# A change to a kernel

A Trainium2 kernel in raw Bass. Each change is traced through the code before it is run; then its result is given, and at the end why.

## The inputs

The reference program's inputs, by name, type and shape:

~~~text
x: float32 [2, 256, 128]
ctx_1024: float32 [2, 512, 128]
mask_1x1xSxS2_ik1: int32 [1, 1, 256, 512]
L0_attn_Wq: float32 [128, 1024]
L0_attn_bq: float32 [1024]
L0_attn_Wk: float32 [128, 1024]
L0_attn_bk: float32 [1024]
L0_attn_Wv: float32 [128, 1024]
L0_attn_bv: float32 [1024]
L0_attn_Wo: float32 [1024, 128]
L0_attn_bo: float32 [128]
L0_xattn_Wq: float32 [128, 128]
L0_xattn_bq: float32 [128]
L0_xattn_Wk: float32 [128, 128]
L0_xattn_bk: float32 [128]
L0_xattn_Wv: float32 [128, 128]
L0_xattn_bv: float32 [128]
L0_xattn_Wo: float32 [128, 128]
L0_xattn_bo: float32 [128]
L0_ffn_gate_w: float32 [128, 8]
L0_ffn_w_gate: float32 [8, 128, 256]
L0_ffn_w_up: float32 [8, 128, 256]
L0_ffn_w_down: float32 [8, 256, 128]
L0_ffn_ws_gate: float32 [128, 256]
L0_ffn_ws_up: float32 [128, 256]
L0_ffn_ws_down: float32 [256, 128]
~~~

## The kernel

This version passes the check below. Parts that the changes do not touch are left out, as marked.

~~~python
from contextlib import ExitStack
import concourse.bass as bass
from concourse import mybir
F32 = mybir.dt.float32
BF16 = mybir.dt.bfloat16
F32R = mybir.dt.float32r
ALU = mybir.AluOpType
ACT = mybir.ActivationFunctionType
AX = mybir.AxisListType
P = 128
B, S, D = 2, 256, 128
C = S // P
NC_ = B * C
T = B * S
H1, HD1 = 16, 64
NP = H1 // 2
H2, HD2 = 16, 8
SK = 512
KC = SK // P
TK = B * SK
PARTS = 3
KSTACK = PARTS * PARTS * HD2
HG = 4
NG = H2 // HG
CW = P // HG
NE, FF = 8, 256
FC = FF // P
EPS = 1e-5
BIG_PARTS = ((0, 0), (0, 1), (1, 0))
MASKED = 1e30
BANK = 512
SCALE1 = 1.0 / 8.0
SCALE2 = float(HD2) ** -0.5
PT_SLOTS = 8
WARM_UP = 8
PT_BANK, O_BANK, MID_BANK = 4, 6, 7
N_SELF = B * NP
N_CROSS = B * H2
LAG_T, LAG_V = 2, 3
LAST_G = N_SELF + N_CROSS + LAG_T + 1
BETWEEN = {
# ... lines 42 to 67 left out
O_READY = {max(n for n in VALUES2 if (k, KC - 1) in VALUES2[n]) + 1: k for k in range(B * NG)}
SPLIT_N = 5
FFN_G, FFN_EARLY = N_SELF + N_CROSS + 1, 3
LAG_D = 2
N_FFN = B * (NE + 1)
FFN_BETWEEN = {
# ... lines 74 to 80 left out
    11: [("weights", 1, 0)],
}
WO1 = {p + LAG_V + 1: [(0, p)] for p in range(NP)}
for p in range(NP):
    WO1.setdefault(max(NP + p + LAG_V + 1, 14 + p // 2), []).append((1, p))
def items():
    out = [("ctx_t", 0, "act"), ("ctx_t", 1, "act"), ("kx", 0, "act"), ("x_t", 0, "dve"), ("kx", 1, "act")]
    for p in range(NP):
        if p == 2:
            out += [("vx", 0, "act"), ("vx", 1, "act")]
        out += [("q", p, "act"), ("k", p, "dve")]
    return out
ITEMS = items()
V_BANKS = (7, 4, 5, 6)
V_ITEMS = {g: [(c, half) for c in (2 * g, 2 * g + 1) for half in (0, 1)] for g in range(NC_ // 2)}
def evacuated(j):
    engine = ITEMS[j][2]
    return engine, sum(1 for x in ITEMS[:j + 1] if x[2] == engine)
def index_of(kind, which):
    return [x[:2] for x in ITEMS].index((kind, which))
def build(nc, a, out):
    with ExitStack() as ctx:
        def sb(name, shape, dt=F32):
            return ctx.enter_context(nc.sbuf_tensor(name, shape, dt))
        def retired(name, shape, dt=F32):
            with nc.sbuf_tensor(name, shape, dt) as t:
                return t
        def part_tiles(name, count):
            return [sb(f"{name}_parts{i}", [P, FF], F32R) for i in range(count)]
        def sem(name):
            return ctx.enter_context(nc.semaphore(name))
        ps = ctx.enter_context(nc.psum_tensor("ps", [P, 8, BANK], F32))
        ident = sb("ident", [P, P])
        x_in = sb("x_in", [P, NC_, D])
# ... lines 115 to 126 left out
        x_hat_t = sb("x_hat_t", [P, T])
# ... lines 128 to 131 left out
        wq1, wk1, wv1 = (w_in1[:, i, :] for i in range(3))
# ... lines 133 to 145 left out
        wv1_parts, xv_parts = v_parts[:, :, 0:H1 * HD1], v_parts[:, :, H1 * HD1:]
# ... lines 147 to 150 left out
        sum1 = sb("sum1", [P, 2, 2, C])
        rec1 = sb("rec1", [P, 2, 2, C])
        prob1 = sb("prob1", [P, 3, 2, C * S])
        prob1_t = sb("prob1_t", [P, 2, 2, C * S])
        prob1_flat = prob1[:, :, :, :].rearrange("p a r n -> p (a r n)")
        prob1_t_flat = prob1_t[:, :, :, :].rearrange("p a r n -> p (a r n)")
        k2_parts = prob1_flat[:, 0:PARTS * TK // 2].bitcast(BF16).rearrange("p (j t) -> p j t", j=PARTS)
        mask_in = prob1_t_flat[:, 0:C * SK].bitcast(mybir.dt.int32).rearrange("p (c k) -> p c k", c=C)
        ctx_in = prob1_t_flat[:, C * SK:C * SK + B * KC * D].rearrange("p (c d) -> p c d", d=D)
        context = retired("context", [P, 3, TK])
        wu = sb("wu", [P, NE + 1, FF])
        tiles += part_tiles("context", 3)
        ctx_t, k2_t, k2_rest = (context[:, i, :] for i in range(3))
        wq2 = sb("wq2", [P, D])
        wk2 = sb("wk2", [P, D])
        wv2 = sb("wv2", [P, D])
        wo2 = sb("wo2", [P, D])
        bv2 = sb("bv2", [P, H2, HD2])
        mask_add = sb("mask_add", [P, C, SK])
        q2_t = sb("q2_t", [P, S])
        q2_rest = sb("q2_rest", [P, S])
        q2_parts = sb("q2_parts", [P, PARTS, S], BF16)
        k2_stack = sb("k2_stack", [KSTACK, H2, TK], BF16)
        q2_stack = sb("q2_stack", [KSTACK, H2, T], BF16)
        v2 = sb("v2", [P, B * KC, H2, CW])
        low2 = sb("low2", [P, 2, C])
        o_raw = sb("o_raw", [P, S])
        rec2 = sb("rec2", [P, C, HG])
        o2 = sb("o2", [P, NC_, D])
        o2_t = sb("o2_t", [P, S])
        def attn_tile(t, i):
            return t[:, 2 * i:2 * i + 2, :].rearrange("p a n -> p (a n)")
# ... lines 183 to 207 left out
        rest = sb("rest", [P, NC_, NE])
        w_e = sb("w_e", [P, NC_, NE])
        col = sb("col", [P, 6, NC_])
        k2_dram = nc.dram_tensor("k2_dram", [PARTS, D, TK], BF16, kind="Internal").ap()
        q2_dram = nc.dram_tensor("q2_dram", [B, PARTS, D, S], BF16, kind="Internal").ap()
        d_x, d_wk2, d_wv2, d_wq2 = map(sem, ("d_x", "d_wk2", "d_wv2", "d_wq2"))
        d_ctx = [sem(f"d_ctx{b}") for b in range(B)]
        d_wq1, d_wk1, d_wv1, d_wo1 = map(sem, ("d_wq1", "d_wk1", "d_wv1", "d_wo1"))
        d_bias, d_mask, d_bo, d_wo2, d_ffn, d_wd = map(sem, ("d_bias", "d_mask", "d_bo", "d_wo2", "d_ffn", "d_wd"))
        d_kdram, d_kstack, d_out = map(sem, ("d_kdram", "d_kstack", "d_out"))
        d_qdram = [sem(f"d_qdram{b}") for b in range(B)]
        d_qstack = [sem(f"d_qstack{b}") for b in range(B)]
        s_const, s_ident = map(sem, ("s_const", "s_ident"))
        s_dve, s_pool = map(sem, ("s_dve", "s_pool"))
        s_v = sem("s_v")
        s_vev = {0: sem("s_vev_act"), 1: sem("s_vev_dve")}
        s_item = sem("s_item")
        s_ev = {"act": sem("s_ev_act"), "dve": sem("s_ev_dve")}
        s_bq = sem("s_bq")
        s_var, s_rstd, s_xhat, s_xhat_ps, s_xhat_t = map(sem, ("s_var", "s_rstd", "s_xhat", "s_xhat_ps", "s_xhat_t"))
        s_kparts, s_qparts, s_maskadd = map(sem, ("s_kparts", "s_qparts", "s_maskadd"))
        s_xbo, s_x1, s_x1bo, s_x2 = map(sem, ("s_xbo", "s_x1", "s_x1bo", "s_x2"))
        s_score1, s_low1, s_exp1, s_rec1, s_norm1 = map(sem, ("s_score1", "s_low1", "s_exp1", "s_rec1", "s_norm1"))
        s_turn1, s_pt1, s_pv1, s_o1 = map(sem, ("s_turn1", "s_pt1", "s_pv1", "s_o1"))
        s_wo, s_q2ps = map(sem, ("s_wo", "s_q2ps"))
        s_v2 = sem("s_v2")
        s_score2, s_low2, s_exp2 = map(sem, ("s_score2", "s_low2", "s_exp2"))
        s_turn2a, s_turn2b, s_pt2a, s_pt2b = map(sem, ("s_turn2a", "s_turn2b", "s_pt2a", "s_pt2b"))
        s_pv2, s_oraw, s_oturn, s_o2 = map(sem, ("s_pv2", "s_oraw", "s_oturn", "s_o2"))
        s_o2turn, s_o2t = map(sem, ("s_o2turn", "s_o2t"))
        s_vparts, s_wparts, s_xparts = map(sem, ("s_vparts", "s_wparts", "s_xparts"))
        s_logit, s_lshift, s_gexp, s_we = map(sem, ("s_logit", "s_lshift", "s_gexp", "s_we"))
        s_g, s_u, s_silu, s_hid, s_y, s_ypart, s_acc = map(sem, (
            "s_g", "s_u", "s_silu", "s_hid", "s_y", "s_ypart", "s_acc"))
        def chunks(ap):
            return ap.rearrange("b (c p) d -> p (b c) d", p=P)
        block = ctx.enter_context(nc.Block())
        @block.sync
        def _(sp):
            def load(dst, src, s):
                sp.dma_start(dst, src).then_inc(s, 16)
            load(x_in[:, :, :], chunks(a["x"]), d_x)
            for b in range(B):
                load(ctx_in[:, b * KC:(b + 1) * KC, :], chunks(a["ctx_1024"])[:, b * KC:(b + 1) * KC, :], d_ctx[b])
            load(wk2[:, :], a["L0_xattn_Wk"], d_wk2)
            load(wq1, a["L0_attn_Wq"], d_wq1)
            load(wk1, a["L0_attn_Wk"], d_wk1)
            load(wv2[:, :], a["L0_xattn_Wv"], d_wv2)
            load(wv1, a["L0_attn_Wv"], d_wv1)
            load(mask_in, a["mask_1x1xSxS2_ik1"].rearrange("a b (c p) k -> p (a b c) k", p=P), d_mask)
            load(wq2[:, :], a["L0_xattn_Wq"], d_wq2)
            load(wo1[:, :, :], a["L0_attn_Wo"].rearrange("(p r) n -> r p n", r=P), d_wo1)
            load(wo2[:, :], a["L0_xattn_Wo"], d_wo2)
            sp.wait_ge(s_kparts, 1)
            load(k2_dram.rearrange("j r t -> r j t"), k2_parts, d_kdram)
            sp.wait_ge(d_kdram, 16)
            for j in range(PARTS):
                for i in range(PARTS):
                    r = (j * PARTS + i) * HD2
                    load(k2_stack[r:r + HD2, :, :], k2_dram[j].rearrange("(d h) t -> d h t", d=HD2), d_kstack)
            sp.wait_ge(s_v, NC_ * 2)
            load(wg[:, 0:NE, :], a["L0_ffn_w_gate"].rearrange("e d f -> d e f"), d_ffn)
            load(wu[:, 0:NE, :], a["L0_ffn_w_up"].rearrange("e d f -> d e f"), d_ffn)
            load(wg[:, NE, :], a["L0_ffn_ws_gate"], d_ffn)
            load(wu[:, NE, :], a["L0_ffn_ws_up"], d_ffn)
            load(gate_w[:, :], a["L0_ffn_gate_w"], d_ffn)
            for b in range(B):
                sp.wait_ge(s_qparts, b + 1)
                load(q2_dram[b].rearrange("i r t -> r i t"), q2_parts[:, :, :], d_qdram[b])
                sp.wait_ge(d_qdram[b], 16)
                for j in range(PARTS):
                    r = j * PARTS * HD2
                    load(q2_stack[r:r + PARTS * HD2, :, b * S:(b + 1) * S],
                         q2_dram[b].rearrange("i (d h) t -> (i d) h t", d=HD2), d_qstack[b])
                if b == 0:
                    sp.wait_ge(s_pv1, N_SELF)
                    load(wd[:, 0:NE, :, :], a["L0_ffn_w_down"].rearrange("e (f r) n -> r e f n", r=P), d_wd)
                    load(wd[:, NE, :, :], a["L0_ffn_ws_down"].rearrange("(f r) n -> r f n", r=P), d_wd)
            out_c = chunks(out)
            for b in range(B):
                sp.wait_ge(s_ypart, (b + 1) * (NE + 1))
                load(out_c[:, b * C:(b + 1) * C, :], y_out[:, b * C:(b + 1) * C, :], d_out)
            sp.wait_ge(d_out, 16 * B)
        @block.gpsimd
        def _(pool):
            chain = [0]
            def link(ins):
                chain[0] += 1
                ins.then_inc(s_pool, 1)
                pool.wait_ge(s_pool, chain[0])
            link(nc.gpsimd.memset(ident[:, :], 0.0))
            nc.gpsimd.affine_select(out=ident[:, :], in_=ident[:, :], compare_op=ALU.not_equal, fill=1.0,
                                    base=0, pattern=[[-1, P]], channel_multiplier=1).then_inc(s_ident, 1)
            link(nc.gpsimd.memset(minus_half[:, :], -0.5))
            def reciprocal_std(k, first, count):
                pool.wait_ge(s_var, k + 1)
                link(nc.gpsimd.tensor_scalar(var_eps[:, first:first + count], mean_var[:, first:first + count, 1],
                                             EPS, None, ALU.add))
                nc.gpsimd.tensor_tensor(rstd[:, first:first + count], var_eps[:, first:first + count],
                                        minus_half[:, first:first + count], ALU.pow).then_inc(s_rstd, 1)
            reciprocal_std(0, 0, NC_)
            nc.gpsimd.memset(v2[:, :, :, HD2 + 1:CW], 0.0)
            nc.gpsimd.memset(v2[:, :, :, HD2:HD2 + 1], 1.0).then_inc(s_const, 1)
            for e in range(NE):
                nc.gpsimd.memset(rank[:, :, e], float(NE - e)).then_inc(s_const, 1)
            pool.dma_start(bo1[:, :], a["L0_attn_bo"].rearrange("(o n) -> o n", o=1).to_broadcast([P, D])).then_inc(d_bo, 16)
            pool.dma_start(bo2[:, :], a["L0_xattn_bo"].rearrange("(o n) -> o n", o=1).to_broadcast([P, D])).then_inc(d_bo, 16)
            pool.dma_start(bv2[:, :, :], a["L0_xattn_bv"].rearrange("(o h d) -> o h d", o=1, d=HD2)
                           .to_broadcast([P, H2, HD2])).then_inc(d_bo, 16)
            def split(full, parts):
                link(nc.gpsimd.tensor_copy(parts[0], full))
                return nc.gpsimd.tensor_tensor(parts[1], full, parts[0].bitcast(F32), ALU.subtract)
            pool.wait_ge(d_wv1, 16)
            split(wv1, [wv1_parts[:, i, :] for i in range(2)]).then_inc(s_vparts, 1)
            pool.wait_ge(s_ev["dve"], evacuated(index_of("x_t", 0))[1])
            split(x_hat_t[:, :], [xv_parts[:, i, :] for i in range(2)]).then_inc(s_vparts, 1)
            pool.wait_ge(d_x, 16)
            pool.wait_ge(d_bo, 48)
            for c in range(NC_):
                nc.gpsimd.tensor_tensor(x_bo[:, c, :], x_in[:, c, :], bo1[:, :], ALU.add).then_inc(s_xbo, 1)
            def split_tokens(b):
                pool.wait_ge(s_xhat_t, 3 + b)
                split(x_hat_t[:, b * S:(b + 1) * S], [t[:, :] for t in x_parts[b]]).then_inc(s_xparts, 1)
            def split_weights(i):
                which, k = divmod(i, NE + 1)
                e = (k - 1) % (NE + 1)
                if i == 0:
                    pool.wait_ge(d_ffn, 16 * 5)
                    pool.wait_ge(s_score1, 2 * N_SELF)
                    pool.wait_ge(s_pv1, N_SELF)
                    pool.wait_ge(s_wo, B)
                split((wg, wu)[which][:, e, :], [t[:, :] for t in w_parts[which][e]]).then_inc(s_wparts, 1)
            pool.wait_ge(s_ev["act"], evacuated(index_of("vx", 1))[1])
            for c in range(B * KC):
                nc.gpsimd.tensor_tensor(v2[:, c, :, 0:HD2], v2[:, c, :, 0:HD2], bv2[:, :, :], ALU.add
                                        ).then_inc(s_v2, 1)
            def add_bo2(b):
                pool.wait_ge(s_x1, b + 1)
                for c in range(b * C, (b + 1) * C):
                    nc.gpsimd.tensor_tensor(x1_bo[:, c, :], x1[:, c, :], bo2[:, :], ALU.add).then_inc(s_x1bo, 1)
            def divide1(s):
                for r in range(2):
                    pool.wait_ge(s_rec1, 2 * s + r + 1)
                    pr = prob1[:, s % 3, r, :].rearrange("p (c i) -> p c i", c=C)
                    nc.gpsimd.tensor_tensor(pr, pr, rec1[:, s % 2, r, :].unsqueeze(2).to_broadcast([P, C, S]),
                                            ALU.mult).then_inc(s_norm1, 1)
# ... lines 354 to 368 left out
            for i in range(N_FFN):
# ... lines 370 to 373 left out
                if 1 <= k < NE:
                    pool.wait_ge(s_ypart, i + 1)
                    if k > 1:
                        pool.wait_ge(s_acc, b * (NE - 1) + k - 1)
                    sums = acc[:, b * C:(b + 1) * C, :]
                    nc.gpsimd.tensor_tensor(sums, sums, y_part[k % 2], ALU.add).then_inc(s_acc, 1)
        @block.scalar
        def _(act):
            act.dma_start(biases[:, :], a["biases"]).then_inc(d_bias, 16)
            act.wait_ge(d_bias, 16)
            nc.scalar.mul(bq1_s[:, :], bias1[:, 0, :], -SCALE1).then_inc(s_bq, 1)
            def evacuate(j, kind, which):
                act.wait_ge(s_item, j + 1)
                bank = ps[:, j % 8, :]
                if kind == "ctx_t":
                    ins = nc.scalar.copy(ctx_t[:, which * BANK:(which + 1) * BANK], bank)
                elif kind == "kx":
                    ins = nc.scalar.activation(k2_t[:, which * BANK:(which + 1) * BANK], bank, ACT.Identity,
                                               bias=bias2[:, 1:2])
                elif kind == "vx":
                    ins = nc.scalar.copy(v2[:, which * KC:(which + 1) * KC, :, 0:HD2],
                                         bank.rearrange("p (c h d) -> p c h d", c=KC, h=H2))
                elif kind == "q":
                    if which == 0:
                        act.wait_ge(s_bq, 1)
                    ins = nc.scalar.activation(q1_t[:, which, :], bank, ACT.Identity,
                                               bias=bq1_s[:, which:which + 1], scale=-SCALE1)
                ins.then_inc(s_ev["act"], 1)
            for j, (kind, which, engine) in enumerate(ITEMS):
                if engine == "act":
                    evacuate(j, kind, which)
            def x_hat_evac(k, b):
                act.wait_ge(s_xhat_ps, k)
                nc.scalar.copy(x_hat_t[:, b * S:(b + 1) * S], ps[:, MID_BANK, 0:S]).then_inc(s_xhat_t, 1)
            act.wait_ge(d_kdram, 16)
            def between(what):
                kind, b, _ = what
                if kind == "turned":
                    x_hat_evac(1 + b, b)
                elif kind == "turned2":
                    x_hat_evac(3 + b, b)
                elif kind == "turned_o2":
                    act.wait_ge(s_o2turn, b + 1)
                    nc.scalar.copy(o2_t[:, :], ps[:, MID_BANK, S:2 * S]).then_inc(s_o2t, 1)
                elif kind == "gate_exp":
                    act.wait_ge(s_lshift, b + 1)
                    nc.scalar.activation(gate_e[:, b * C:(b + 1) * C, :], logit[:, b * C:(b + 1) * C, :], ACT.Exp
                                         ).then_inc(s_gexp, 1)
            def exp1(s):
                for r in range(2):
                    act.wait_ge(s_low1, 2 * s + r + 1)
                    if s >= 2:
                        act.wait_ge(s_rec1, 2 * (s - 2) + r + 1)
                    if s >= 3:
                        act.wait_ge(s_turn1, 2 * (s - 3) + r + 1)
                    for c in range(C):
                        e = nc.scalar.activation(prob1[:, s % 3, r, c * S:(c + 1) * S],
                                                 ps[:, 2 * (s % 2) + r, c * S:(c + 1) * S], ACT.Exp,
                                                 bias=low1[:, s % 2, r, c:c + 1], scale=-1.0,
                                                 accum_out=sum1[:, s % 2, r, c:c + 1])
                    e.then_inc(s_exp1, 1)
            def silu_step(i):
                act.wait_ge(s_g, i + 1)
                if i >= 2:
                    act.wait_ge(s_hid, i - 1)
                nc.scalar.activation(silu[i % 2], ps[:, i % 2, :], ACT.Silu).then_inc(s_silu, 1)
                for what in FFN_BETWEEN.get(i, ()):
                    between(what)
            def values_evac(g):
                for i, (c, half) in enumerate(V_ITEMS[g]):
                    if half == 0:
                        act.wait_ge(s_v, len(V_BANKS) * g + i + 1)
                        nc.scalar.copy(v1[:, c, 0:BANK], ps[:, V_BANKS[i], :]).then_inc(s_vev[0], 1)
            def exp2(n):
                for c in range(C):
                    act.wait_ge(s_low2, C * n + c + 1)
                    if n >= 3 and c == 0:
                        act.wait_ge(s_turn2b, n - 2)
                    nc.scalar.activation(prob2[n % 3][:, c, :], score2[n % 2][:, c, :], ACT.Exp,
                                         bias=low2[:, n % 2, c:c + 1], scale=-1.0).then_inc(s_exp2, 1)
            for g in range(LAST_G + 2):
# ... lines 455 to 463 left out
                if n in O_READY:
                    k = O_READY[n]
                    act.wait_ge(s_pv2, k + 1)
                    if k >= 1:
                        act.wait_ge(s_oturn, k)
                    nc.scalar.copy(o_raw[:, :], ps[:, O2_BANK[k], 0:S]).then_inc(s_oraw, 1)
                if 0 <= n < N_CROSS:
                    exp2(n)
                if 0 <= g - LAG_V < N_SELF:
                    b, p = divmod(g - LAG_V, NP)
                    act.wait_ge(s_pv1, g - LAG_V + 1)
                    nc.scalar.activation(o1_t[:, b, p, :], ps[:, O_BANK, 0:S], ACT.Identity,
                                         bias=bias1[:, 2, p:p + 1]).then_inc(s_o1, 1)
                if 0 <= n - LAG_T < N_CROSS:
                    act.wait_ge(s_turn2b, n - LAG_T + 1)
                    nc.scalar.copy(prob2_t[(n - LAG_T) % PT_SLOTS][:, 2:4, :],
                                   ps[:, PT_BANK + 1, :].rearrange("p (k t) -> p k t", k=2)).then_inc(s_pt2b, 1)
# ... lines 481 to 485 left out
        def _(pe):
            mm, turn = nc.tensor.matmul, nc.tensor.transpose
            pe.wait_ge(s_ident, 1)
            for _ in range(WARM_UP):
                mm(ps[:, MID_BANK, 0:P], ident[:, :], ident[:, :], start=True, stop=True)
            for j, (kind, which, _) in enumerate(ITEMS):
                bank = ps[:, j % 8, :]
                if j >= 8:
                    engine, value = evacuated(j - 8)
                    pe.wait_ge(s_ev[engine], value)
                if kind == "ctx_t":
                    pe.wait_ge(d_ctx[which], 16)
                    for c in range(KC):
                        last = turn(bank[:, c * P:(c + 1) * P], ctx_in[:, which * KC + c, :], ident[:, :])
                elif kind == "kx":
                    if which == 0:
                        pe.wait_ge(d_wk2, 16)
                        pe.wait_ge(s_ev["act"], 2)
                    last = mm(bank, wk2[:, :], ctx_t[:, which * BANK:(which + 1) * BANK], start=True, stop=True)
                elif kind == "vx":
                    if which == 0:
                        pe.wait_ge(d_wv2, 16)
                    for c in range(KC):
                        t = (which * KC + c) * P
                        last = mm(bank[:, c * P:(c + 1) * P], ctx_t[:, t:t + P], wv2[:, :], start=True, stop=True)
                elif kind == "x_t":
                    pe.wait_ge(s_xhat, 1)
                    for c in range(NC_):
                        last = turn(bank[:, c * P:(c + 1) * P], x_hat[:, c, :], ident[:, :])
                else:
                    if which == 0:
                        pe.wait_ge(d_wq1 if kind == "q" else d_wk1, 16)
                    if kind == "q" and which == 0:
                        pe.wait_ge(s_ev["dve"], evacuated(index_of("x_t", 0))[1])
                    w = wq1 if kind == "q" else wk1
                    last = mm(bank, w[:, which * P:(which + 1) * P], x_hat_t[:, :], start=True, stop=True)
                last.then_inc(s_item, 1)
            def out_proj1(b, p):
                if p == 0:
                    if b == 0:
                        pe.wait_ge(d_wo1, 16)
                    else:
                        pe.wait_ge(s_qparts, 1)
                pe.wait_ge(s_o1, NP * b + p + 1)
                for c in range(C):
                    last = mm(ps[:, MID_BANK, c * P:(c + 1) * P], o1_t[:, b, p, c * P:(c + 1) * P], wo1[:, p, :],
                              start=p == 0 and c == 0, stop=p == NP - 1 and c == C - 1)
                if p == NP - 1:
                    last.then_inc(s_wo, 1)
            def out_proj2(b):
                if b == 0:
                    pe.wait_ge(d_wo2, 16)
                pe.wait_ge(s_o2t, b + 1)
                for c in range(C):
                    last = mm(ps[:, MID_BANK, c * P:(c + 1) * P], o2_t[:, c * P:(c + 1) * P], wo2[:, :],
                              start=True, stop=True)
                last.then_inc(s_wo, 1)
            def turn_o2(b):
                if b == 1:
                    pe.wait_ge(s_lshift, 1)
                pe.wait_ge(s_o2, NG * (b + 1))
                for c in range(C):
                    last = turn(ps[:, MID_BANK, S + c * P:S + (c + 1) * P], o2[:, b * C + c, :], ident[:, :])
                last.then_inc(s_o2turn, 1)
            def turn_x_hat(k, b):
                pe.wait_ge(s_xhat, k + 1)
                for c in range(C):
                    last = turn(ps[:, MID_BANK, c * P:(c + 1) * P], x_hat[:, b * C + c, :], ident[:, :])
                last.then_inc(s_xhat_ps, 1)
            def query2(b):
                if b == 0:
                    pe.wait_ge(d_wq2, 16)
                pe.wait_ge(s_xhat_t, b + 1)
                mm(ps[:, MID_BANK, S:2 * S], wq2[:, :], x_hat_t[:, b * S:(b + 1) * S],
                   start=True, stop=True).then_inc(s_q2ps, 1)
            def gate(b):
                if b == 0:
                    pe.wait_ge(d_ffn, 16 * 5)
                pe.wait_ge(s_xhat_t, 3 + b)
                for c in range(C):
                    t = b * S + c * P
                    last = mm(ps[:, MID_BANK, S + c * NE:S + (c + 1) * NE], x_hat_t[:, t:t + P], gate_w[:, :],
                              start=True, stop=True)
                last.then_inc(s_logit, 1)
            def between(what):
                kind, b, c = what
                if kind == "turn":
                    turn_x_hat(1 + b, b)
                elif kind == "q":
                    query2(b)
                elif kind == "turn_o2":
                    turn_o2(b)
                elif kind == "wo2":
                    out_proj2(b)
                elif kind == "turn2":
                    turn_x_hat(3 + b, b)
                elif kind == "gate":
                    gate(b)
            def scores1(s):
                b, p = divmod(s, NP)
                for r in range(2):
                    if s >= 2:
                        pe.wait_ge(s_exp1, 2 * (s - 2) + r + 1)
                    rows = slice(HD1 * r, HD1 * (r + 1))
                    for c in range(C):
                        last = mm(ps[:, 2 * (s % 2) + r, c * S:(c + 1) * S],
                                  q1_t[rows, p, b * S + c * P:b * S + (c + 1) * P],
                                  k1_t[rows, p, b * S:(b + 1) * S], start=True, stop=True)
                    last.then_inc(s_score1, 1)
            def values1(s):
                b, p = divmod(s, NP)
                pe.wait_ge(s_pt1, 2 * (s + 1))
                if s >= 1:
                    pe.wait_ge(s_o1, s)
                for c in range(C):
                    for r in range(2):
                        h = 2 * p + r
                        last = mm(ps[HD1 * r:HD1 * (r + 1), O_BANK, 0:S],
                                  v1[:, b * C + c, h * HD1:(h + 1) * HD1],
                                  prob1_t[:, s % 2, r, c * S:(c + 1) * S], start=c == 0, stop=c == C - 1)
                last.then_inc(s_pv1, 1)
# ... lines 607 to 619 left out
            def scores2(n):
                b, h = divmod(n, H2)
                if n == 0:
                    pe.wait_ge(d_kstack, 16 * PARTS * PARTS)
                if h == 0:
                    pe.wait_ge(d_qstack[b], 16 * PARTS)
                for c in range(C):
                    if n >= 2:
# ... lines 628 to 631 left out
                    mm(ps[:, 2 * (n % 2) + c, :], q2_stack[:, h, t:t + P],
                       k2_stack[:, h, b * SK:(b + 1) * SK], start=True, stop=True).then_inc(s_score2, 1)
            def values2(k, kc):
                b, hg = divmod(k, NG)
                if kc == 0:
# ... lines 637 to 642 left out
                    else:
                        pe.wait_ge(s_o1, N_SELF)
                        pe.wait_ge(s_const, 1 + NE)
                        pe.wait_ge(s_v2, B * KC)
                for g in range(HG):
                    last = mm(ps[CW * g:CW * (g + 1), O2_BANK[k], 0:S], v2[:, b * KC + kc, HG * hg + g, :],
# ... lines 649 to 651 left out
            def turn_outputs2(k):
                pe.wait_ge(s_oraw, k + 1)
                for c in range(C):
                    last = turn(ps[:, O2_BANK[k], S + c * P:S + (c + 1) * P], o_raw[:, c * P:(c + 1) * P], ident[:, :])
                last.then_inc(s_oturn, 1)
            def turn2(n):
                pe.wait_ge(s_exp2, C * (n + 1))
                for half, done, free in ((0, s_turn2a, s_pt2a), (1, s_turn2b, s_pt2b)):
# ... lines 660 to 663 left out
                    for k2 in range(2):
                        kc = 2 * half + k2
                        for c in range(C):
                            last = turn(ps[:, PT_BANK + half, k2 * S + c * P:k2 * S + (c + 1) * P],
                                        prob2[n % 3][:, c, kc * P:(kc + 1) * P], ident[:, :])
                    last.then_inc(done, 1)
            def values_of_tokens(g):
                for i, (c, half) in enumerate(V_ITEMS[g]):
                    if g == 0:
                        if i == 0:
                            pe.wait_ge(s_vparts, 2)
                        engine, value = evacuated(max(j for j in range(len(ITEMS)) if j % 8 == V_BANKS[i]))
                        pe.wait_ge(s_ev[engine], value)
                    else:
                        pe.wait_ge(s_vev[half], 2 * (g - 1) + i // 2 + 1)
                    for j, (xi, wi) in enumerate(BIG_PARTS):
                        last = mm(ps[:, V_BANKS[i], :], xv_parts[:, xi, c * P:(c + 1) * P],
                                  wv1_parts[:, wi, half * BANK:(half + 1) * BANK],
                                  start=j == 0, stop=j == len(BIG_PARTS) - 1)
                    last.then_inc(s_v, 1)
            def expert_step(i):
                if i == 0:
                    pe.wait_ge(s_low2, C * N_CROSS)
                if i < N_FFN:
# ... lines 688 to 693 left out
                    if i == 0:
                        pe.wait_ge(s_wparts, 2 * (NE + 1))
                    def up(bank, which):
                        for f in range(FC):
                            for j, (wi, xi) in enumerate(BIG_PARTS):
                                last = mm(ps[:, bank, f * S:(f + 1) * S],
                                          w_parts[which][e][wi][:, f * P:(f + 1) * P], x_parts[b][xi][:, :],
                                          start=j == 0, stop=j == len(BIG_PARTS) - 1)
                        return last
# ... lines 703 to 755 left out
        def _(dve):
            chain = [0]
            def link(ins):
                chain[0] += 1
                ins.then_inc(s_dve, 1)
                dve.wait_ge(s_dve, chain[0])
            def statistics(k, src, first, count):
                for c in range(first, first + count):
                    ins = nc.vector.bn_stats(stats[:, c, :], src[:, c, :])
                link(ins)
                for c in range(first, first + count):
                    ins = nc.vector.bn_aggr(mean_var[:, c, :], stats[:, c, :])
                ins.then_inc(s_var, 1)
            def normalise(k, src, first, count):
                dve.wait_ge(s_var, k + 1)
                dve.wait_ge(s_rstd, k + 1)
                for c in range(first, first + count):
                    ins = nc.vector.tensor_scalar(x_hat[:, c, :], src[:, c, :], mean_var[:, c, 0:1],
                                                  rstd[:, c:c + 1], ALU.subtract, ALU.mult)
                ins.then_inc(s_xhat, 1)
            dve.wait_ge(d_x, 16)
            statistics(0, x_in, 0, NC_)
            normalise(0, x_in, 0, NC_)
            def split(full, rest_, parts):
                link(nc.vector.tensor_copy(parts[:, 0, :], full))
                link(nc.vector.tensor_tensor(rest_, full, parts[:, 0, :], ALU.subtract))
                link(nc.vector.tensor_copy(parts[:, 1, :], rest_))
                return nc.vector.tensor_tensor(parts[:, 2, :], rest_, parts[:, 1, :], ALU.subtract)
            for j, (kind, which, engine) in enumerate(ITEMS):
                if engine != "dve":
                    continue
                if (kind, which) == ("k", 0):
                    dve.wait_ge(d_bias, 16)
                dve.wait_ge(s_item, j + 1)
                bank = ps[:, j % 8, :]
                if kind == "x_t":
                    ins = nc.vector.tensor_copy(x_hat_t[:, :], bank)
                else:
                    ins = nc.vector.tensor_scalar(k1_t[:, which, :], bank, bias1[:, 1, which:which + 1], None, ALU.add)
                ins.then_inc(s_ev["dve"], 1)
                if (kind, which) == ("k", 1):
                    dve.wait_ge(s_ev["act"], evacuated(index_of("kx", 1))[1])
                    split(k2_t, k2_rest, k2_parts).then_inc(s_kparts, 1)
                if (kind, which) == ("k", 4):
                    dve.wait_ge(d_mask, 16)
                    nc.vector.tensor_scalar(mask_add[:, :, :], mask_in, 0, MASKED, ALU.is_equal, ALU.mult
                                            ).then_inc(s_maskadd, 1)
            def residual(k, b, dst, src, done):
                dve.wait_ge(s_wo, k + 1)
                ins = nc.vector.tensor_tensor(dst[:, b * C:(b + 1) * C, :],
                                              ps[:, MID_BANK, 0:C * P].rearrange("p (c n) -> p c n", c=C),
                                              src[:, b * C:(b + 1) * C, :], ALU.add)
                ins.then_inc(done, 1)
                dve.wait_ge(done, b + 1)
            def between(what):
                kind, b, c = what
                if kind == "residual":
                    dve.wait_ge(s_xbo, C * (b + 1))
                    residual(b, b, x1, x_bo, s_x1)
                    statistics(1 + b, x1, b * C, C)
                elif kind == "x_hat":
                    normalise(1 + b, x1, b * C, C)
                elif kind == "parts":
                    dve.wait_ge(s_q2ps, b + 1)
                    if b >= 1:
                        dve.wait_ge(d_qdram[b - 1], 16)
                    link(nc.vector.tensor_scalar(q2_t[:, :], ps[:, MID_BANK, S:2 * S], bias2[:, 0:1], -SCALE2,
                                                 ALU.add, ALU.mult))
                    split(q2_t[:, :], q2_rest[:, :], q2_parts).then_inc(s_qparts, 1)
                elif kind == "residual2":
                    dve.wait_ge(s_x1bo, C * (b + 1))
                    residual(2 + b, b, x2, x1_bo, s_x2)
                    statistics(3 + b, x2, b * C, C)
                elif kind == "x_hat2":
                    normalise(3 + b, x2, b * C, C)
                elif kind == "shift":
                    shift_logits(b)
                elif kind == "weights":
                    gate_weights(b)
            v = nc.vector
            def rows_of(b):
                return slice(b * C, (b + 1) * C)
            def wide(i, b):
                return col[:, i, rows_of(b)].unsqueeze(2).to_broadcast([P, C, NE])
            def shift_logits(b):
                cs = rows_of(b)
                dve.wait_ge(s_logit, b + 1)
                link(v.tensor_copy(logit[:, cs, :],
                                   ps[:, MID_BANK, S:S + C * NE].rearrange("p (c e) -> p c e", c=C)))
                link(v.tensor_reduce(col[:, 0, cs], logit[:, cs, :], AX.X, ALU.max))
                v.tensor_tensor(logit[:, cs, :], logit[:, cs, :], wide(0, b), ALU.subtract).then_inc(s_lshift, 1)
            def gate_weights(b):
                cs = rows_of(b)
# ... lines 849 to 852 left out
                def first_largest(values, to):
                    link(v.tensor_reduce(col[:, 3, cs], values, AX.X, ALU.max))
                    link(v.tensor_tensor(pick[:, cs, :], values, wide(3, b), ALU.is_equal))
                    link(v.tensor_tensor(pick[:, cs, :], pick[:, cs, :], rank[:, cs, :], ALU.mult))
                    link(v.tensor_reduce(col[:, 4, cs], pick[:, cs, :], AX.X, ALU.max))
                    link(v.tensor_tensor(to, pick[:, cs, :], wide(4, b), ALU.is_equal))
# ... lines 859 to 868 left out
            def low_scores1(s):
                for r in range(2):
                    dve.wait_ge(s_score1, 2 * s + r + 1)
                    nc.vector.tensor_reduce(low1[:, s % 2, r, :],
                                            ps[:, 2 * (s % 2) + r, :].rearrange("p (c i) -> p c i", c=C),
                                            AX.X, ALU.min).then_inc(s_low1, 1)
            def low_scores2(n):
                for c in range(C):
                    dve.wait_ge(s_score2, C * n + c + 1)
                    if n >= 2:
                        dve.wait_ge(s_exp2, C * (n - 2) + c + 1)
                    nc.vector.tensor_tensor_reduce(out=score2[n % 2][:, c, :], in0=ps[:, 2 * (n % 2) + c, :],
                                                   in1=mask_add[:, c, :], scale=1.0, scalar=3e38,
                                                   op0=ALU.add, op1=ALU.min, accum_out=low2[:, n % 2, c:c + 1]
                                                   ).then_inc(s_low2, 1)
            def values_evac(g):
                for i, (c, half) in enumerate(V_ITEMS[g]):
                    if half == 1:
                        dve.wait_ge(s_v, len(V_BANKS) * g + i + 1)
                        nc.vector.tensor_copy(v1[:, c, BANK:2 * BANK], ps[:, V_BANKS[i], :]).then_inc(s_vev[1], 1)
            def bank_y(i):
                return ps[:, 4 + i % 2, 0:C * D].rearrange("p (c n) -> p c n", c=C)
            def outputs(i):
# ... lines 892 to 901 left out
                else:
                    dve.wait_ge(s_acc, (b + 1) * (NE - 1))
                    for c in range(C):
                        ins = v.scalar_tensor_tensor(out=y_out[:, b * C + c, :], in0=bank_y(i)[:, c, :],
                                                     scalar=w_e[:, b * C + c, k - 1:k], in1=acc[:, b * C + c, :],
                                                     op0=ALU.mult, op1=ALU.add)
                    ins.then_inc(s_ypart, 1)
            def hidden_step(i):
                if i < N_FFN:
# ... lines 911 to 923 left out
            for g in range(LAST_G + 1):
# ... lines 925 to 940 left out
                if 0 <= g - LAG_T < N_SELF:
                    for r in range(2):
                        dve.wait_ge(s_turn1, 2 * (g - LAG_T) + r + 1)
                        nc.vector.tensor_copy(prob1_t[:, g % 2, r, :], ps[:, PT_BANK + r, :]).then_inc(s_pt1, 1)
                if 0 <= n - LAG_T < N_CROSS:
                    dve.wait_ge(s_turn2a, n - LAG_T + 1)
# ... lines 947 to 962 left out
INPUTS = ["x", "ctx_1024", "mask_1x1xSxS2_ik1", "biases"]
# ... lines 964 to 966 left out
def kernel(**inputs):
# ... lines 968 to 970 left out
    nc = bacc.Bacc("TRN2", target_bir_lowering=False, num_devices=1)
    laid = dict(inputs)
    columns = [np.asarray(inputs["L0_attn_" + w]).reshape(NP, P).T for w in ("bq", "bk", "bv")]
    columns += [np.asarray(inputs["L0_xattn_" + w]).reshape(H2, HD2).T.reshape(P, 1) for w in ("bq", "bk")]
    for w in ("L0_xattn_Wq", "L0_xattn_Wk"):
        laid[w] = np.asarray(inputs[w]).reshape(D, H2, HD2).transpose(0, 2, 1).reshape(D, D)
    laid["biases"] = np.concatenate(columns, axis=1)
    arrays, aps = {}, {}
    for name in INPUTS:
        array = np.ascontiguousarray(laid[name])
        arrays[f"in_{name}"] = array
        aps[name] = nc.dram_tensor(f"in_{name}", array.shape, mybir.dt.from_np(array.dtype), kind="ExternalInput").ap()
    out = nc.dram_tensor("out", (B, S, D), F32, kind="ExternalOutput").ap()
# ... lines 984 to 986 left out
~~~

## The check

Each version is built for the chip and then run in the instruction-level simulator with its race detector on. The run must end, and the outputs must be finite and agree with the reference within bounds. A version can fail by a data race, a semaphore race, a deadlock, NaN or inf, wrong values, a read of memory that it has not written, or a refusal by the build. The simulator fills memory that was never written with NaN and refuses most reads of bytes that still belong to an earlier tile.

## Change 1, to the kernel above

~~~diff
--- before.py
+++ after.py
@@ -84,10 +84,8 @@
 for p in range(NP):
     WO1.setdefault(max(NP + p + LAG_V + 1, 14 + p // 2), []).append((1, p))
 def items():
-    out = [("ctx_t", 0, "act"), ("ctx_t", 1, "act"), ("kx", 0, "act"), ("x_t", 0, "dve"), ("kx", 1, "act")]
+    out = [("kx", 0, "act"), ("kx", 1, "act"), ("x_t", 0, "dve"), ("vx", 0, "act"), ("vx", 1, "act")]
     for p in range(NP):
-        if p == 2:
-            out += [("vx", 0, "act"), ("vx", 1, "act")]
         out += [("q", p, "act"), ("k", p, "dve")]
     return out
 ITEMS = items()
@@ -154,9 +152,8 @@
         prob1_t = sb("prob1_t", [P, 2, 2, C * S])
         prob1_flat = prob1[:, :, :, :].rearrange("p a r n -> p (a r n)")
         prob1_t_flat = prob1_t[:, :, :, :].rearrange("p a r n -> p (a r n)")
-        k2_parts = prob1_flat[:, 0:PARTS * TK // 2].bitcast(BF16).rearrange("p (j t) -> p j t", j=PARTS)
+        k2_parts = prob1_flat[:, PARTS * TK // 2:PARTS * TK].bitcast(BF16).rearrange("p (j t) -> p j t", j=PARTS)
         mask_in = prob1_t_flat[:, 0:C * SK].bitcast(mybir.dt.int32).rearrange("p (c k) -> p c k", c=C)
-        ctx_in = prob1_t_flat[:, C * SK:C * SK + B * KC * D].rearrange("p (c d) -> p c d", d=D)
         context = retired("context", [P, 3, TK])
         wu = sb("wu", [P, NE + 1, FF])
         tiles += part_tiles("context", 3)
@@ -171,6 +168,7 @@
         q2_rest = sb("q2_rest", [P, S])
         q2_parts = sb("q2_parts", [P, PARTS, S], BF16)
         k2_stack = sb("k2_stack", [KSTACK, H2, TK], BF16)
+        qk_parts = retired("qk_parts", [P, 2, 2, H1 * HD1], F32R)
         q2_stack = sb("q2_stack", [KSTACK, H2, T], BF16)
         v2 = sb("v2", [P, B * KC, H2, CW])
         low2 = sb("low2", [P, 2, C])
@@ -211,8 +209,8 @@
         k2_dram = nc.dram_tensor("k2_dram", [PARTS, D, TK], BF16, kind="Internal").ap()
         q2_dram = nc.dram_tensor("q2_dram", [B, PARTS, D, S], BF16, kind="Internal").ap()
         d_x, d_wk2, d_wv2, d_wq2 = map(sem, ("d_x", "d_wk2", "d_wv2", "d_wq2"))
-        d_ctx = [sem(f"d_ctx{b}") for b in range(B)]
-        d_wq1, d_wk1, d_wv1, d_wo1 = map(sem, ("d_wq1", "d_wk1", "d_wv1", "d_wo1"))
+        d_ctx, d_wv1, d_wo1 = map(sem, ("d_ctx", "d_wv1", "d_wo1"))
+        d_qk = [[sem(f"d_w{n}1_{half}") for half in range(2)] for n in "qk"]
         d_bias, d_mask, d_bo, d_wo2, d_ffn, d_wd = map(sem, ("d_bias", "d_mask", "d_bo", "d_wo2", "d_ffn", "d_wd"))
         d_kdram, d_kstack, d_out = map(sem, ("d_kdram", "d_kstack", "d_out"))
         d_qdram = [sem(f"d_qdram{b}") for b in range(B)]
@@ -223,7 +221,7 @@
         s_vev = {0: sem("s_vev_act"), 1: sem("s_vev_dve")}
         s_item = sem("s_item")
         s_ev = {"act": sem("s_ev_act"), "dve": sem("s_ev_dve")}
-        s_bq = sem("s_bq")
+        s_bq, s_whi, s_qkparts, s_xhi = map(sem, ("s_bq", "s_whi", "s_qkparts", "s_xhi"))
         s_var, s_rstd, s_xhat, s_xhat_ps, s_xhat_t = map(sem, ("s_var", "s_rstd", "s_xhat", "s_xhat_ps", "s_xhat_t"))
         s_kparts, s_qparts, s_maskadd = map(sem, ("s_kparts", "s_qparts", "s_maskadd"))
         s_xbo, s_x1, s_x1bo, s_x2 = map(sem, ("s_xbo", "s_x1", "s_x1bo", "s_x2"))
@@ -246,12 +244,9 @@
         def _(sp):
             def load(dst, src, s):
                 sp.dma_start(dst, src).then_inc(s, 16)
-            load(x_in[:, :, :], chunks(a["x"]), d_x)
-            for b in range(B):
-                load(ctx_in[:, b * KC:(b + 1) * KC, :], chunks(a["ctx_1024"])[:, b * KC:(b + 1) * KC, :], d_ctx[b])
+            load(x_in[:, :, :], a["x"], d_x)
+            load(ctx_t, a["ctx_1024"], d_ctx)
             load(wk2[:, :], a["L0_xattn_Wk"], d_wk2)
-            load(wq1, a["L0_attn_Wq"], d_wq1)
-            load(wk1, a["L0_attn_Wk"], d_wk1)
             load(wv2[:, :], a["L0_xattn_Wv"], d_wv2)
             load(wv1, a["L0_attn_Wv"], d_wv1)
             load(mask_in, a["mask_1x1xSxS2_ik1"].rearrange("a b (c p) k -> p (a b c) k", p=P), d_mask)
@@ -305,11 +300,11 @@
                                              EPS, None, ALU.add))
                 nc.gpsimd.tensor_tensor(rstd[:, first:first + count], var_eps[:, first:first + count],
                                         minus_half[:, first:first + count], ALU.pow).then_inc(s_rstd, 1)
-            reciprocal_std(0, 0, NC_)
             nc.gpsimd.memset(v2[:, :, :, HD2 + 1:CW], 0.0)
             nc.gpsimd.memset(v2[:, :, :, HD2:HD2 + 1], 1.0).then_inc(s_const, 1)
             for e in range(NE):
                 nc.gpsimd.memset(rank[:, :, e], float(NE - e)).then_inc(s_const, 1)
+            reciprocal_std(0, 0, NC_)
             pool.dma_start(bo1[:, :], a["L0_attn_bo"].rearrange("(o n) -> o n", o=1).to_broadcast([P, D])).then_inc(d_bo, 16)
             pool.dma_start(bo2[:, :], a["L0_xattn_bo"].rearrange("(o n) -> o n", o=1).to_broadcast([P, D])).then_inc(d_bo, 16)
             pool.dma_start(bv2[:, :, :], a["L0_xattn_bv"].rearrange("(o h d) -> o h d", o=1, d=HD2)
@@ -319,8 +314,11 @@
                 return nc.gpsimd.tensor_tensor(parts[1], full, parts[0].bitcast(F32), ALU.subtract)
             pool.wait_ge(d_wv1, 16)
             split(wv1, [wv1_parts[:, i, :] for i in range(2)]).then_inc(s_vparts, 1)
-            pool.wait_ge(s_ev["dve"], evacuated(index_of("x_t", 0))[1])
-            split(x_hat_t[:, :], [xv_parts[:, i, :] for i in range(2)]).then_inc(s_vparts, 1)
+            pool.wait_ge(s_ev["act"], evacuated(index_of("kx", 1))[1])
+            link(nc.gpsimd.tensor_copy(k2_parts[:, 0, :], k2_t))
+            link(nc.gpsimd.tensor_tensor(k2_rest, k2_t, k2_parts[:, 0, :], ALU.subtract))
+            link(nc.gpsimd.tensor_copy(k2_parts[:, 1, :], k2_rest))
+            nc.gpsimd.tensor_tensor(k2_parts[:, 2, :], k2_rest, k2_parts[:, 1, :], ALU.subtract).then_inc(s_kparts, 1)
             pool.wait_ge(d_x, 16)
             pool.wait_ge(d_bo, 48)
             for c in range(NC_):
@@ -380,14 +378,16 @@
         @block.scalar
         def _(act):
             act.dma_start(biases[:, :], a["biases"]).then_inc(d_bias, 16)
+            for half in range(2):
+                for i, w in enumerate((wq1, wk1)):
+                    cols = slice(half * BANK, (half + 1) * BANK)
+                    act.dma_start(w[:, cols], a["L0_attn_W" + "qk"[i]][:, cols]).then_inc(d_qk[i][half], 16)
             act.wait_ge(d_bias, 16)
             nc.scalar.mul(bq1_s[:, :], bias1[:, 0, :], -SCALE1).then_inc(s_bq, 1)
             def evacuate(j, kind, which):
                 act.wait_ge(s_item, j + 1)
                 bank = ps[:, j % 8, :]
-                if kind == "ctx_t":
-                    ins = nc.scalar.copy(ctx_t[:, which * BANK:(which + 1) * BANK], bank)
-                elif kind == "kx":
+                if kind == "kx":
                     ins = nc.scalar.activation(k2_t[:, which * BANK:(which + 1) * BANK], bank, ACT.Identity,
                                                bias=bias2[:, 1:2])
                 elif kind == "vx":
@@ -399,13 +399,23 @@
                     ins = nc.scalar.activation(q1_t[:, which, :], bank, ACT.Identity,
                                                bias=bq1_s[:, which:which + 1], scale=-SCALE1)
                 ins.then_inc(s_ev["act"], 1)
+            def high_weights(half):
+                cols = slice(half * BANK, (half + 1) * BANK)
+                for i, w in enumerate((wq1, wk1)):
+                    act.wait_ge(d_qk[i][half], 16)
+                    nc.scalar.copy(qk_parts[:, i, 0, cols], w[:, cols]).then_inc(s_whi, 1)
             for j, (kind, which, engine) in enumerate(ITEMS):
+                if (kind, which) == ("kx", 0):
+                    high_weights(0)
+                elif kind == "x_t":
+                    act.wait_ge(s_item, j + 1)
+                    nc.scalar.copy(xv_parts[:, 0, :], ps[:, j % 8, :]).then_inc(s_xhi, 1)
+                    high_weights(1)
                 if engine == "act":
                     evacuate(j, kind, which)
             def x_hat_evac(k, b):
                 act.wait_ge(s_xhat_ps, k)
                 nc.scalar.copy(x_hat_t[:, b * S:(b + 1) * S], ps[:, MID_BANK, 0:S]).then_inc(s_xhat_t, 1)
-            act.wait_ge(d_kdram, 16)
             def between(what):
                 kind, b, _ = what
                 if kind == "turned":
@@ -421,6 +431,8 @@
                                          ).then_inc(s_gexp, 1)
             def exp1(s):
                 for r in range(2):
+                    if s == 1 and r == 1:
+                        act.wait_ge(d_kdram, 16)
                     act.wait_ge(s_low1, 2 * s + r + 1)
                     if s >= 2:
                         act.wait_ge(s_rec1, 2 * (s - 2) + r + 1)
@@ -493,14 +505,10 @@
                 if j >= 8:
                     engine, value = evacuated(j - 8)
                     pe.wait_ge(s_ev[engine], value)
-                if kind == "ctx_t":
-                    pe.wait_ge(d_ctx[which], 16)
-                    for c in range(KC):
-                        last = turn(bank[:, c * P:(c + 1) * P], ctx_in[:, which * KC + c, :], ident[:, :])
-                elif kind == "kx":
+                if kind == "kx":
                     if which == 0:
                         pe.wait_ge(d_wk2, 16)
-                        pe.wait_ge(s_ev["act"], 2)
+                        pe.wait_ge(d_ctx, 16)
                     last = mm(bank, wk2[:, :], ctx_t[:, which * BANK:(which + 1) * BANK], start=True, stop=True)
                 elif kind == "vx":
                     if which == 0:
@@ -513,12 +521,14 @@
                     for c in range(NC_):
                         last = turn(bank[:, c * P:(c + 1) * P], x_hat[:, c, :], ident[:, :])
                 else:
-                    if which == 0:
-                        pe.wait_ge(d_wq1 if kind == "q" else d_wk1, 16)
+                    i = "qk".index(kind)
+                    if which % (NP // 2) == 0:
+                        pe.wait_ge(s_qkparts, 2 * (which // (NP // 2)) + i + 1)
                     if kind == "q" and which == 0:
                         pe.wait_ge(s_ev["dve"], evacuated(index_of("x_t", 0))[1])
-                    w = wq1 if kind == "q" else wk1
-                    last = mm(bank, w[:, which * P:(which + 1) * P], x_hat_t[:, :], start=True, stop=True)
+                    for part, (xi, wi) in enumerate(BIG_PARTS):
+                        last = mm(bank, qk_parts[:, i, wi, which * P:(which + 1) * P], xv_parts[:, xi, :],
+                                  start=part == 0, stop=part == len(BIG_PARTS) - 1)
                 last.then_inc(s_item, 1)
             def out_proj1(b, p):
                 if p == 0:
@@ -671,7 +681,7 @@
                 for i, (c, half) in enumerate(V_ITEMS[g]):
                     if g == 0:
                         if i == 0:
-                            pe.wait_ge(s_vparts, 2)
+                            pe.wait_ge(s_vparts, 1)
                         engine, value = evacuated(max(j for j in range(len(ITEMS)) if j % 8 == V_BANKS[i]))
                         pe.wait_ge(s_ev[engine], value)
                     else:
@@ -781,6 +791,13 @@
                 link(nc.vector.tensor_tensor(rest_, full, parts[:, 0, :], ALU.subtract))
                 link(nc.vector.tensor_copy(parts[:, 1, :], rest_))
                 return nc.vector.tensor_tensor(parts[:, 2, :], rest_, parts[:, 1, :], ALU.subtract)
+            def low_weights(half):
+                cols = slice(half * BANK, (half + 1) * BANK)
+                for i, w in enumerate((wq1, wk1)):
+                    dve.wait_ge(s_whi, 2 * half + i + 1)
+                    nc.vector.tensor_tensor(qk_parts[:, i, 1, cols], w[:, cols], qk_parts[:, i, 0, cols].bitcast(F32),
+                                            ALU.subtract).then_inc(s_qkparts, 1)
+            low_weights(0)
             for j, (kind, which, engine) in enumerate(ITEMS):
                 if engine != "dve":
                     continue
@@ -789,13 +806,13 @@
                 dve.wait_ge(s_item, j + 1)
                 bank = ps[:, j % 8, :]
                 if kind == "x_t":
-                    ins = nc.vector.tensor_copy(x_hat_t[:, :], bank)
+                    dve.wait_ge(s_xhi, 1)
+                    ins = nc.vector.tensor_tensor(xv_parts[:, 1, :], bank, xv_parts[:, 0, :].bitcast(F32), ALU.subtract)
                 else:
                     ins = nc.vector.tensor_scalar(k1_t[:, which, :], bank, bias1[:, 1, which:which + 1], None, ALU.add)
                 ins.then_inc(s_ev["dve"], 1)
-                if (kind, which) == ("k", 1):
-                    dve.wait_ge(s_ev["act"], evacuated(index_of("kx", 1))[1])
-                    split(k2_t, k2_rest, k2_parts).then_inc(s_kparts, 1)
+                if kind == "x_t":
+                    low_weights(1)
                 if (kind, which) == ("k", 4):
                     dve.wait_ge(d_mask, 16)
                     nc.vector.tensor_scalar(mask_add[:, :, :], mask_in, 0, MASKED, ALU.is_equal, ALU.mult
@@ -974,6 +991,8 @@
     columns += [np.asarray(inputs["L0_xattn_" + w]).reshape(H2, HD2).T.reshape(P, 1) for w in ("bq", "bk")]
     for w in ("L0_xattn_Wq", "L0_xattn_Wk"):
         laid[w] = np.asarray(inputs[w]).reshape(D, H2, HD2).transpose(0, 2, 1).reshape(D, D)
+    laid["x"] = np.asarray(inputs["x"]).reshape(NC_, P, D).transpose(1, 0, 2)
+    laid["ctx_1024"] = np.asarray(inputs["ctx_1024"]).reshape(TK, D).T
     laid["biases"] = np.concatenate(columns, axis=1)
     arrays, aps = {}, {}
     for name in INPUTS:
~~~

### Trace

1. Hunks in order.
   - `items()`: `ctx_t` goes, and both `vx` items move ahead of `q`/`k`. The list shrinks from 23 to 21, so banks `j % 8` and counts in `s_ev` shift.
   - `k2_parts`: moves to floats 1536:3072 of `prob1`. `ctx_in` is removed.
   - `qk_parts`: new retired tile before `q2_stack`.
   - Semaphores: `d_ctx` becomes one, `d_qk` has four, plus `s_whi`, `s_qkparts`, `s_xhi`.
   - SP: loads `x` and `ctx_t` directly and no longer loads `wq1`, `wk1`.
   - Pool: `reciprocal_std(0)` is later. It splits `k2_t`, and the `x_hat_t` split is gone.
   - ACT: four weight DMAs, `high_weights`, the high part of x, and the `d_kdram` wait moved into `exp1`.
   - PE: `kx` waits on `d_ctx`, `q`/`k` use three products, and `s_vparts` is awaited at 1.
   - DVE: `low_weights`, the low part of x, and no k2 split.
   - Host: `x` and `ctx_1024` are laid out anew.

2. New item table: kx0 0, kx1 1, x_t 2, vx0 3, vx1 4, then q_p at 5+2p and k_p at 6+2p, ending with q7 19 and k7 20. ACT counts are kx0 1, kx1 2, vx0 3, vx1 4, q_p 5+p. DVE counts are x_t 1, k_p 2+p. Every consumer computes its value by `evacuated(...)`, so Pool waits for 2 (kx1) and 4 (vx1). Both agree.

3. Layout of inputs. `x` becomes [128, 4, 128], the shape of `x_in`, with token c*128+p at [p, c]. `ctx_1024` becomes [128, 1024] with feature on the partition, which is what the transposes produced. `ctx_t` is written by one DMA. PE waits `d_ctx` at 16 before kx0, and the later `vx` reads follow on PE. Closed.

4. Does `qk_parts` damage a neighbour? Its bytes per partition are 2*2*1024*4 = 16384. `q2_stack` takes 16*512*2 = 16384. The retired range is covered exactly by `q2_stack`, and `v2`, which Pool fills early, starts after it. Writes to `q2_stack` follow `s_qparts`, which follows `s_q2ps`, which PE raises after all items. So the last reads of `qk_parts` come first. The peak does not grow.

5. `k2_parts` inside `prob1`: each slot has 1024 floats, so 1536 is the start of slot 1, r=1, and slot 2 follows. `exp1(0)` writes floats 0:1024, and `exp1(1)` r=0 writes 1024:1536. Neither touches the parts. At `s == 1 and r == 1` ACT waits for `d_kdram` at 16, so the DMA has read everything before float 1536 is written. Slot 2 comes later on ACT. Can the wait block? Pool's `s_kparts` needs only `d_wv1`, `s_ev["act"]` 2 and earlier Pool work. SP issues the store right after. No cycle.

6. Pool's k2 chain: copy, subtract and copy are each linked through `s_pool`, and the final subtract raises `s_kparts`. All operands are SBUF and read at their own partitions. `context` is overlaid by `wu` (9216 bytes) and three 1024-byte tiles. SP loads `wu` after its own `s_kparts` wait and `s_v` 8, so Pool reads of `k2_t` and `k2_rest` and PE reads of `ctx_t` are over.

7. Moved `reciprocal_std(0)`: `minus_half` and its link stay ahead. The memsets wait for nothing, so DVE's `s_rstd` wait is met later but met.

8. Weight parts. ACT raises `s_whi` to 1 (q, half 0), 2 (k, half 0), then 3 and 4. DVE waits `2*half+i+1` and raises `s_qkparts` in the same order. PE waits 1 for q0, 2 for k0, 3 for q4 and 4 for k4; items q0 to q3 use columns 0:512, exactly half 0. Each semaphore has one incrementing engine. The high parts reach PE through DVE's `s_whi` wait. `wq1`/`wk1` bytes, if later reused by FFN weights, are protected by `s_v` 8, behind these PE waits.

9. x parts. Both ACT and DVE read bank 2, a possible collision under the Trainium skill's PSUM page. DVE waits `s_xhi` 1, raised on completion of ACT's copy, so the reads do not overlap. Item 10 reuses bank 2 after `s_ev["dve"]` 1, which covers both. PE's q0 waits for the same value, so both parts exist. `values_of_tokens` needs only Pool's weight split now, and `s_vparts` 1 is that. One PSUM and one SBUF input is legal for DVE.

10. Who reads the first `x_hat_t` now? The old readers were `q`, `k` and Pool's split, all changed. `query2` waits `s_xhat_t` after ACT's later write. Nothing printed reads it unwritten.

11. Cycle check at the start: ACT waits weights, then kx0, kx1, then `s_item` 3. PE reaches x_t after DVE's `normalise`, which precedes `low_weights(0)`. DVE's x_t waits ACT's copy. ACT's `high_weights(1)` waits only DMAs. Everything advances.

12. Handover of banks to attention. V_BANKS 7, 4, 5, 6 now wait for j = 15 (q5), 20 (k7), 13 (q4), 14 (k4). Before, they were 15, 20, 21 (q7) and 22 (k7), so these waits used to cover every evacuation. Now q6 (j=17, bank 1) and q7 (j=19, bank 3) on ACT are not covered. `scores1(0)` writes banks 0 and 1, and its printed lines carry no `s_ev` wait for s=0. Is q6's read of bank 1 ordered before it? `values_of_tokens(1)` would cover it through `s_vev[0]`, raised by ACT after its items. The PE loop that orders these calls, and any wait before it, is in the omitted lines 703 to 755. The question stays open.

13. `scores1(1)` writes banks 2 and 3 and has the same question for q7. Reads of `q1_t` for later pairs fall behind `values_of_tokens(1)` if that runs early.

14. Numerics: high times high plus two cross products is the form the value projection already uses, and it drops only low times low. Semaphores grow by four in the printed names.

15. Forecast: no printed line establishes a fault. The riskiest new access in plain sight is `exp1(1)` over `k2_parts`, closed by `act.wait_ge(d_kdram, 16)`. The residual risk is a race of `scores1(0)` with the evacuation of q6 in bank 1, should the omitted loop lack a wait. A pass is more likely than not.

Verdict before the run: it passes the check (chance of passing: 66 in 100).

### Result

The version failed with a data race.

~~~text
PsumBankConflict: PSUM bank conflict (core 0): PE WRITE(ps) and the earlier Activation READ(ps) both use PSUM bank 1, partitions 0-31, and nothing orders them: the earlier instruction is Activation instruction #22 and engine PE is only synchronized with Activation instructions through #21.
Prior Instruction I-385 : ACT Activation wait:S[s_item]>=18 out=[dt.float32@q1_t_set+3072:[[4096, 128], [1, 512]]] in=[dt.float32@ps_set+512:[[4096, 128], [1, 512]], dt.float32@bq1_s_set+6:[[8, 128], [1, 1]], -0.125, 0] func=ActivationFunctionType.Identity  update:S[s_ev_act]++1
Current Instruction I-1005 :  PE Matmult out=[dt.float32@ps_set+512:[[4096, 128], [1, 256]]] in=[dt.float32@k1_t_set+262144:[[4096, 64], [1, 256]], dt.float32@q1_t_set+262144:[[4096, 64], [1, 128]]] start_tensor_calc=True stop_tensor_calc=True tile_size=(64, 128) tile_position=(64, 0) 
~~~

## Why change 1 failed

Another version passed the same check. Against the failing version:

~~~diff
--- before.py
+++ after.py
@@ -596,6 +596,9 @@
                 for r in range(2):
                     if s >= 2:
                         pe.wait_ge(s_exp1, 2 * (s - 2) + r + 1)
+                    else:
+                        engine, value = evacuated(max(j for j in range(len(ITEMS)) if j % 8 == 2 * s + r))
+                        pe.wait_ge(s_ev[engine], value)
                     rows = slice(HD1 * r, HD1 * (r + 1))
                     for c in range(C):
                         last = mm(ps[:, 2 * (s % 2) + r, c * S:(c + 1) * S],
~~~

The rule comes from the message, and the Trainium skill's PSUM page agrees: two engines may not touch one bank and quadrant unordered. The reader is `q` item 6: `s_item` at 18 means j = 17, which is bank 1, and `bq1_s_set+6` confirms it. The writer is `scores1(0)` with r = 1, whose first matmul writes bank `2 * (s % 2) + r` = 1 and reads its operands from partitions 64 onward. For `s` below 2 `scores1` has no wait for an evacuation.

The cover came from `values_of_tokens(0)`, which waits for the last item of banks 7, 4, 5, 6. In the passing kernel these were items 15, 20, 21 and 22, and 21 and 22 are q7 and k7, the last on ACT and DVE. With 21 items they become 15, 20, 13 and 14. The highest ACT item is now 15, q5. Counting ACT's five DMAs, q5 is instruction #21 and q6 is #22, as the message says.

The repair's `else` branch waits for the last item of each score bank: k5, q6, k6 and q7. For bank 1 that is `s_ev["act"]` at 11. This orders the pair, so it is a cure. On a chip nothing orders it either. By the skill page an overlap raises `PSUM_COLLISION` and corrupts the read, and a late read would copy scores into `q1_t` (not run).

The trace in hindsight. Step 12 found the exact pair, q6 in bank 1 against `scores1(0)`, and the right loss of cover, then left it open. Step 15 weighed it as "residual risk" and ranked `exp1(1)` over `k2_parts` as the riskiest access, although that one was closed. The benefit of the doubt went to an unseen wait. The printed facts pointed the other way: `scores1` waits only under `if s >= 2:`, and the one printed guard that used to reach q7, the `max(j for j in range(len(ITEMS)) if j % 8 == V_BANKS[i])` wait, now stops at q5. The rescue by `values_of_tokens(1)` was a guess about call order.

Step 13 raised q7 against bank 3 at `scores1(1)`; no run reported that pair, and the passing version waits for it with `s_ev["act"]` at 12. The counts recheck: 21 items, q6 as ACT evacuation 11, 16384 bytes for both `qk_parts` and `q2_stack`, and four more semaphores net.

To carry over. When items rotating through `j % 8` banks are removed or reordered, recompute the last item of every bank and the highest item per engine that a later wait reaches. A phase that reuses banks without a wait of its own may have been covered only by the old numbering.
